# A change to a kernel

A Trainium2 kernel in raw Bass. Each change is traced through the code before it is run; then its result is given, and at the end why.

## The inputs

From the reference program:

~~~python
kernel_name = 'mk_xattn_seq_d2_seqx_r4_763e9c'
~~~

The reference program's inputs, by name, type and shape:

~~~text
x: float32 [4, 1024, 256]
ctx_1024: float32 [4, 154, 256]
L0_xattn_Wq: float32 [256, 256]
L0_xattn_Wk: float32 [256, 256]
L0_xattn_Wv: float32 [256, 256]
L1_xattn_W_Q: float32 [256, 1024]
L1_xattn_W_K: float32 [256, 1024]
L1_xattn_W_V: float32 [256, 1024]
L1_xattn_W_O: float32 [1024, 256]
L1_xattn_ln_gamma: float32 [256]
L1_xattn_ln_beta: float32 [256]
~~~

## The kernel

This version passes the check below. Parts that the changes do not touch are left out, as marked.

~~~python
import concourse.bass as bass
from concourse import mybir
from contextlib import ExitStack
F32 = mybir.dt.float32
F32R = mybir.dt.float32r
ALU = mybir.AluOpType
ACT = mybir.ActivationFunctionType
AX = mybir.AxisListType
P = 128
B, S, J, D = 4, 1024, 154, 256
H, DK = 16, 64
KD = D // P
JT = J - P
TR = 32
JP = P + TR
JW = 192
CH = 512
NT = CH // P
NC = B * S // CH
G = 4
HG = H // G
NS = G * NT
PAIR = 2 * DK
EPS = 1e-5
MASKED = -1.0e9
ZEROED, BLANKED = 6, 5
BANKS = 3
PLACES = ("first", "mid", "last")
KV_STEPS = ((2, 5, 9, 13), (2, 6, 10, 14))
CTX_STEP, X_STEP = 0, 1
PROJECT_STEPS = (7, 8)
NORM_STEPS = (4, 5)
def step_jobs(c, s):
    own, prev, nxt = 0 <= c < NC, 1 <= c <= NC, -1 <= c < NC - 1
    second = c % 2 == 1
    b = c // 2
    at = {place: [] for place in PLACES}
    if nxt and second and s == 0:
        at["mid"].append(("values0", b + 1))
        at["last"].append(("mix0", b + 1))
    if nxt:
        for kind, start in (("turn_y", 4), ("attend0", 3), ("turn_p0", 2), ("scores0", 1)):
            t, between = divmod(s - start, 2)
            if 0 <= t < NT and not between:
                at["mid"].append((kind, c + 1, t))
    if s % 2 == 0:
        g, pair = divmod(s // 2 - 2, 2)
        if g >= 0 and own:
            at["first"].append(("attend", c, g, pair))
        if g < 0 and prev:
            at["first"].append(("attend", c - 1, G + g, pair))
    else:
        g, pair = divmod((s + 5) // 2, 2)
        if g < G and own:
            at["first"].append(("queries", c, g, pair))
        if g >= G and nxt:
            at["first"].append(("queries", c + 1, g - G, pair))
    for half in range(2):
        g, r = divmod(s - PROJECT_STEPS[half], NT)
        if r == 0 and g >= 0 and own:
            at["last"].append(("project", c, g, half))
        if r == 0 and g < 0 and prev:
            at["last"].append(("project", c - 1, g + G, half))
    if s in KV_STEPS[second]:
        g = KV_STEPS[second].index(s)
        if second and nxt:
            at["last"].append(("keys", b + 1, g))
        if not second and own:
            at["last"].append(("values", b, g))
    return at
SETUP_JOBS = [("fold0",)]
BY_DVE_ALONE = ("attend0", "project")
def number_jobs():
    order = list(SETUP_JOBS)
    for c in range(-1, NC + 1):
        for s in range(NS):
            at = step_jobs(c, s)
            order += [job for place in PLACES for job in at[place]]
    return ({job: k for k, job in enumerate(order)},
            {job: k for k, job in enumerate(j for j in order if j[0] not in BY_DVE_ALONE)})
JOB, ACT_JOB = number_jobs()
def bank_of(job):
    return JOB[job] % BANKS
class Period:
    def __init__(self, c0, i=None):
        self.c, self.i = c0, i
    def at(self, count):
        base = count(self.c)
        if self.i is None:
            return base
        rise = count(self.c + 2) - base
        assert count(self.c + 4) == base + 2 * rise
        return base + self.i * rise if rise else base
    def moved(self, job, c):
        by = c - self.c
        if not by:
            return job
        if job[0] in ("keys", "values", "values0", "mix0"):
            by //= 2
        return (job[0], job[1] + by) + job[2:]
    def done(self, job):
        return self.at(lambda c: JOB[self.moved(job, c)] + 1)
    def done_act(self, job):
        return self.at(lambda c: ACT_JOB[self.moved(job, c)] + 1)
    @property
    def own(self):
        return 0 <= self.c < NC
    @property
    def next(self):
        return -1 <= self.c < NC - 1
    def scored(self, s):
        if s + 2 < NS:
            return (self.c, s + 2) if self.own else None
        return (self.c + 1, s + 2 - NS) if self.next else None
    def summed(self, s):
        if s + 1 < NS:
            return (self.c, s + 1) if self.own else None
        return (self.c + 1, s + 1 - NS) if self.next else None
    def splits_weights(self, s):
        second = self.c % 2 == 1
        if s + 1 in KV_STEPS[second] and (self.next if second else self.own):
            return KV_STEPS[second].index(s + 1)
        return None
    def splits_ctx(self, s):
        return s == CTX_STEP and self.c % 2 == 1 and self.next
    def splits_x(self, s):
        return s == X_STEP and self.next
def kv_job_before(c, w):
    b = c // 2
    if c % 2 == 1:
        return ("keys", b + 1, w - 1) if w else ("values", b, G - 1)
    return ("values", b, w - 1) if w else ("keys", b, G - 1)
def run_periods(engine, period):
    period(Period(-1))
    period(Period(0))
    with engine.Fori(0, (NC - 2) // 2) as i:
        period(Period(1, i))
        period(Period(2, i))
    period(Period(NC - 1))
    period(Period(NC))
def cross_attention(nc, xT, x, ctxT, wq0T, wk0T, wv0, wq, wk, wv, wo, gamma, beta, out):
    es = ExitStack()
    with es:
        def sb(name, shape, dt=F32):
            return es.enter_context(nc.sbuf_tensor(name, shape, dt))
        def sem(name):
            return es.enter_context(nc.semaphore(name))
        def split(name, shape):
            return sb(name + "_hi", shape, F32R), sb(name + "_lo", shape, F32R)
        xT_raw = sb("xT_raw", [P, KD, CH])
        x_rows = sb("x_rows", [P, NT, D])
        ctx_raw = sb("ctx_raw", [P, KD, JW])
        wkv_raw = sb("wkv_raw", [P, 2, KD, D])
        gamma_b = sb("gamma_b", [P, D])
        beta_b = sb("beta_b", [P, D])
        xs = split("xs", [P, KD, CH])
        ctx = split("ctx", [P, KD, JW])
        ctx_tail = split("ctx_tail", [P, KD, HG, TR])
        wkv = split("wkv", [P, KD, D])
# ... lines 160 to 202 left out
        def raw_tail(k):
            return ctx_raw[:, k, P:JP].unsqueeze(1).broadcast_to([P, HG, TR])
        score_bank = [es.enter_context(nc.psum_tensor(f"scores{n}", [P, 512], F32)) for n in range(BANKS)]
        job_bank = [es.enter_context(nc.psum_tensor(f"job{n}", [P, 512], F32)) for n in range(BANKS)]
        turned_main = es.enter_context(nc.psum_tensor("turned_main", [P, 512], F32))
        turned_tail = es.enter_context(nc.psum_tensor("turned_tail", [P, 512], F32))
        small_in = sem("small_in")
        ctx_in = sem("ctx_in")
        xT_in = sem("xT_in")
        x_rows_in = sem("x_rows_in")
        wkv_in = [sem("wkv_in0"), sem("wkv_in1")]
# ... lines 214 to 222 left out
        ctx_hi = sem("ctx_hi")
        ctx_lo = sem("ctx_lo")
        x_hi = sem("x_hi")
        x_lo = sem("x_lo")
        wkv_hi = sem("wkv_hi")
        wkv_lo = sem("wkv_lo")
        filled = sem("filled")
        act_part = sem("act_part")
        emptied = sem("emptied")
# ... lines 232 to 259 left out
        def _(sp):
            def ahead(value):
                return value if isinstance(value, int) else sp.snap(value)
            def period(per):
                c, second = per.c, per.c % 2 == 1
                w = wk_v if second else wv_v
                loads_kv = per.next if second else per.own
                place = {}
                if per.next:
                    place["x"] = ahead(per.at(lambda c: c + 2) % NC)
                if second and per.next:
                    place["ctx"] = ahead(per.at(lambda c: (c + 1) // 2 + 1) % B)
                if c >= 1:
                    place["out"] = [ahead(per.at(lambda c: 2 * (c - 1) + half)) for half in range(2)]
                for s in range(NS):
                    if s == 0 and loads_kv:
                        for g in range(2):
                            if c >= 0:
                                sp.wait_ge(wkv_lo, per.at(lambda c: G * (c + 1) - 2 + g + 1))
                            sp.dma_start(wkv_raw[:, g, :, :], w[g]).then_inc(wkv_in[g], 16)
                    if s == CTX_STEP + 1 and second and per.next:
                        sp.wait_ge(ctx_lo, per.at(lambda c: (c + 1) // 2 + 1))
                        sp.dma_start(ctx_raw[:, :, 0:J], ctx_v[place["ctx"]]).then_inc(ctx_in, 16)
                    if s == X_STEP + 1 and per.next:
                        sp.wait_ge(x_lo, per.at(lambda c: c + 2))
                        sp.dma_start(xT_raw[:, :, :], xT_v[place["x"]]).then_inc(xT_in, 16)
                    if s == 11 and per.next:
                        sp.wait_ge(emptied, per.done(("attend0", c + 1, NT - 1)))
                        sp.dma_start(x_rows[:, :, :], x_v[place["x"]]).then_inc(x_rows_in, 16)
                    g = per.splits_weights(s)
                    if g is not None and g < 2:
                        sp.wait_ge(wkv_lo, per.at(lambda c: G * (c + 1) + g + 1))
                        sp.dma_start(wkv_raw[:, g, :, :], w[g + 2]).then_inc(wkv_in[g], 16)
                    for half in range(2):
                        if c >= 1 and s == NORM_STEPS[half] + 2:
                            sp.wait_ge(shifted, per.at(lambda c: 2 * (c - 1) + half + 1))
                            sp.dma_start(out_v[place["out"][half]],
                                         normed[:, half, :, :]).then_inc(normed_free[half], 16)
                    if c == -1 and s == 1:
                        sp.dma_start(wq_raw, wq.rearrange("(k p) n -> p k n", p=P)).then_inc(wq_in, 16)
                        sp.dma_start(wo_raw, wo.rearrange("(k p) n -> p k n", p=P)).then_inc(wo_in, 16)
                if c == -1:
                    sp.dma_start(gamma_b[:, :], gamma.partition_broadcast(P)).then_inc(affine_in, 16)
                    sp.dma_start(beta_b[:, :], beta.partition_broadcast(P)).then_inc(affine_in, 16)
            for dst, src in ((wk0_raw, wk0T), (wq0_raw, wq0T), (wv0_raw, wv0)):
                sp.dma_start(dst, src.rearrange("(k p) n -> p k n", p=P)).then_inc(small_in, 16)
            sp.wait_ge(zeroed, 1)
            sp.dma_start(ctx_raw[:, :, 0:J], ctx_v[0]).then_inc(ctx_in, 16)
            sp.dma_start(xT_raw[:, :, :], xT_v[0]).then_inc(xT_in, 16)
            sp.dma_start(x_rows[:, :, :], x_v[0]).then_inc(x_rows_in, 16)
            run_periods(sp, period)
            for half in range(2):
                sp.wait_ge(normed_free[half], 16 * NC + 1)
            sp.wait_ge(xT_in, 16 * (NC + 1))
            sp.wait_ge(x_rows_in, 16 * (NC + 1))
            sp.wait_ge(ctx_in, 16 * (B + 1))
        @block.gpsimd
        def _(pool):
            for half in range(2):
                pool.memset(normed[:, half, :, :], 0.0).then_inc(normed_free[half], 1)
            pool.memset(probs[:, :, :], 0.0).then_inc(blanked, 1)
            for blank in (*v_tail, *keys):
                pool.memset(blank[:, :, :].bitcast(F32), 0.0).then_inc(blanked, 1)
            pool.wait_ge(zeroed, 3)
            pool.affine_select(out=ident[:, :], in_=ident[:, :], compare_op=ALU.not_equal, fill=1.0,
                               base=0, pattern=[[-1, P]], channel_multiplier=1).then_inc(shaped, 1)
            for t in range(2):
                pool.affine_select(out=mask[:, t, :], in_=mask[:, t, :], compare_op=ALU.is_ge,
                                   fill=MASKED, base=t * P, pattern=[[-1, J]],
                                   channel_multiplier=1).then_inc(shaped, 1)
            def affine(per, half):
                k = per.at(lambda c: 2 * (c - 1) + half + 1)
                pool.wait_ge(centred, k)
                pool.tensor_tensor(normed[:, half, :, :], normed[:, half, :, :],
                                   gamma_b[:, :].unsqueeze(1).broadcast_to([P, 2, D]), ALU.mult)\
                    .then_inc(scaled, 1)
                pool.wait_ge(scaled, k)
                pool.tensor_tensor(normed[:, half, :, :], normed[:, half, :, :],
                                   beta_b[:, :].unsqueeze(1).broadcast_to([P, 2, D]), ALU.add)\
                    .then_inc(shifted, 1)
            def period(per):
                for s in range(NS):
                    at = per.summed(s)
                    if at:
                        c1, s1 = at
                        by = c1 - per.c
                        t = s1 % NT
                        pool.wait_ge(inv_ready, per.at(lambda c: NS * (c + by) + s1 + 1))
                        if c1 > 0 or s1 >= 2:
                            pool.wait_ge(turned, per.at(lambda c: NS * (c + by) + s1 - 1))
                        o = HG * P
                        for dst, first, keys_in in ((probs[:, s1 % 2, 0:o], 0, P), (probs[:, s1 % 2, o:], P, JT)):
                            dst = dst.rearrange("p (h j) -> p h j", h=HG)[:, :, 0:keys_in]
                            last = pool.tensor_tensor(
                                dst, exps[:, s1 % 2, :, first:first + keys_in],
                                inv_sums[:, t, :].unsqueeze(2).broadcast_to([P, HG, keys_in]), ALU.mult)
                        last.then_inc(probs_ready, 1)
                    for half in range(2):
                        if per.c >= 1 and s == NORM_STEPS[half]:
                            pool.wait_ge(var_ready, per.at(lambda c: 2 * (c - 1) + half + 1))
                            pool.tensor_tensor(rstd[:, half, :], var_eps[:, half, :], minus_half[:, :],
                                               ALU.pow).then_inc(rstd_ready, 1)
                        if per.c >= 1 and s == NORM_STEPS[half] + 1:
                            if per.c == 1 and half == 0:
                                pool.wait_ge(affine_in, 32)
                            affine(per, half)
            run_periods(pool, period)
        @block.scalar
        def _(act):
            def copy(dst, src, scale=1.0):
                return act.activation(dst, src, ACT.Copy, scale=scale)
            def job(per, job, bank):
                kind = job[0]
                if kind in BY_DVE_ALONE:
                    return
                if kind != "scores0":
                    act.wait_ge(filled, per.done(job))
                if kind == "fold0":
                    last = copy(fold[0][:, :, :], bank[:, :].rearrange("p (k n) -> p k n", k=KD), 1.0 / 16)
                elif kind == "mix0":
                    last = copy(mix[0][:, :, :], bank[:, 0:2 * JW].rearrange("p (k n) -> p k n", k=KD))
                elif kind == "values0":
                    copy(v0[0][:, :], bank[:, 0:D])
                    last = copy(v0_tail[0:TR, :], bank[0:TR, D:2 * D])
                elif kind == "scores0":
                    t = job[2]
                    act.wait_ge(max0_ready, per.at(lambda c: NT * (c + 1) + t + 1))
                    last = act.activation(exps0[:, t % 2, :], bank[:, 0:J], ACT.Exp,
                                          bias=neg_max0[:, t % 2:t % 2 + 1],
                                          accum_out=sums0[:, t % 2:t % 2 + 1])
                elif kind == "turn_p0":
                    last = copy(pt0[0][:, :], bank[:, 0:2 * P])
                elif kind == "turn_y":
                    t, par = job[2], job[1] % 2
                    last = copy(yT[0][:, par, :, t * P:(t + 1) * P],
                                bank[:, 0:2 * P].rearrange("p (k n) -> p k n", k=KD))
                elif kind == "queries":
                    last = copy(qT[0][:, job[2] % 2, job[3], :], bank[:, :])
                elif kind == "attend":
                    last = copy(cT[0][:, job[2] % 2, job[3], :], bank[:, :])
                elif kind == "values":
                    g = job[2]
                    copy(v_main[:, g * D:(g + 1) * D], bank[:, 0:D])
                    for q in range(HG):
                        o = (q % 2) * DK
                        last = copy(v_tail[0][q * TR:(q + 1) * TR, g, o:o + DK],
                                    bank[q * TR:(q + 1) * TR, D + q * DK:D + (q + 1) * DK])
                elif kind == "keys":
                    g = job[2]
                    src = bank[:, 0:2 * JW].rearrange("p (k n) -> p k n", k=2)
                    for a in range(2):
                        r = slice(a * DK, (a + 1) * DK)
                        last = copy(keys[0][r, 2 * g:2 * g + 2, a * J:(a + 1) * J], src[r, :, 0:J], 1.0 / 8)
                last.then_inc(act_part, 1)
            def jobs(per, s, place):
                for j in step_jobs(per.c, s)[place]:
                    job(per, j, job_bank[bank_of(j)])
            def period(per):
                for s in range(NS):
                    c, g, t = per.c, s // NT, s % NT
                    if c == -1 and s == 2:
                        act.wait_ge(blanked, BLANKED)
                    if c == -1 and s in (4, 12):
                        w, raw = (wq_s, wq_raw) if s == 4 else (wo_s, wo_raw)
                        act.wait_ge(wq_in if s == 4 else wo_in, 16)
                        copy(w[0][:, :, :].rearrange("p k n -> p (k n)"), raw).then_inc(setup_hi, 1)
                    w = per.splits_weights(s)
                    if w is not None:
                        if kv_job_before(c, w) in JOB:
                            act.wait_ge(filled, per.done(kv_job_before(c, w)))
                        act.wait_ge(wkv_in[w % 2], per.at(lambda c: 16 * (2 * (c + 1) + w // 2 + 1)))
                        copy(wkv[0][:, :, :], wkv_raw[:, w % 2, :, :]).then_inc(wkv_hi, 1)
                    if per.splits_ctx(s):
                        act.wait_ge(ctx_in, per.at(lambda c: 16 * ((c + 1) // 2 + 1)))
                        copy(ctx[0][:, :, :], ctx_raw[:, :, :])
                        for k in range(KD):
                            last = copy(ctx_tail[0][:, k, :, :], raw_tail(k))
                        last.then_inc(ctx_hi, 1)
                    if per.splits_x(s):
                        act.wait_ge(xT_in, per.at(lambda c: 16 * (c + 2)))
                        copy(xs[0][:, :, :], xT_raw[:, :, :]).then_inc(x_hi, 1)
                    jobs(per, s, "first")
                    if per.own:
                        act.wait_ge(turned, per.at(lambda c: NS * c + s + 1))
                        if c == 0 and s == 0:
                            act.wait_ge(setup_lo, 5)
                        if t == 0:
                            over = ("attend", c, g - 2, 1) if g >= 2 else ("attend", c - 1, g + 2, 1)
                            if over in JOB:
                                act.wait_ge(filled, per.done(over))
                        copy(pt_main[:, g % 2, :, t * P:(t + 1) * P],
                             turned_main[:, :].rearrange("p (h n) -> p h n", h=HG)).then_inc(main_out, 1)
                        if t == NT - 1:
                            over = ("attend", c, g - 1, 1) if g >= 1 else ("attend", c - 1, G - 1, 1)
                            if over in JOB:
                                act.wait_ge(filled, per.done(over))
                            copy(pt_tail[0][:, :], turned_tail[:, :]).then_inc(tail_hi, 1)
                    jobs(per, s, "mid")
                    if per.scored(s):
                        c1, s1 = per.scored(s)
                        by = c1 - c
                        t1 = s1 % NT
                        for pair in range(2):
                            u = 2 * s1 + pair
                            if pair == 0 and (c1 > 0 or s1 >= 2):
                                act.wait_ge(probs_ready, per.at(lambda c: NS * (c + by) + s1 - 1))
                            act.wait_ge(max_ready, per.at(lambda c: 2 * NS * (c + by) + u + 1))
                            for a in range(2):
                                h = 2 * pair + a
                                last = act.activation(
                                    exps[:, s1 % 2, h, :], score_bank[u % BANKS][:, a * J:(a + 1) * J],
                                    ACT.Exp, bias=neg_max[:, t1, h:h + 1], accum_out=sums[:, t1, h:h + 1])
                            last.then_inc(exp_ready, 1)
                    jobs(per, s, "last")
            act.wait_ge(small_in, 48)
            for dst, src in ((wk0_s[0], wk0_raw), (wq0_s[0], wq0_raw), (wv0_s[0][:, :, :], wv0_raw)):
                copy(dst, src).then_inc(setup_hi, 1)
            for j in SETUP_JOBS:
                job(Period(-1), j, job_bank[bank_of(j)])
            run_periods(act, period)
        @block.vector
        def _(dve):
            def lo(dst, whole, hi):
                return dve.tensor_tensor(dst, whole, hi.bitcast(F32), ALU.subtract)
            def lo_scaled(dst, whole, scale, hi):
                return dve.scalar_tensor_tensor(dst, whole, scale, hi.bitcast(F32), ALU.mult, ALU.subtract)
            def finish_scores0(per, s):
                for j in step_jobs(per.c, s)["mid"]:
                    if j[0] == "scores0":
                        t = j[2] % 2
# ... lines 490 to 492 left out
                        dve.tensor_scalar(probs0[:, t, 0:P], exps0[:, t, 0:P], inv_sums0[:, t:t + 1],
                                          None, ALU.mult)
                        dve.tensor_scalar(
                            probs0[:, t, P:].rearrange("p (r j) -> p r j", j=TR)[:, :, 0:JT],
                            exps0[:, t, P:J].unsqueeze(1).broadcast_to([P, P // TR, JT]),
                            inv_sums0[:, t:t + 1], None, ALU.mult).then_inc(emptied, 1)
            def job(per, job, bank):
                kind = job[0]
                if kind in BY_DVE_ALONE or kind == "scores0":
                    dve.wait_ge(filled, per.done(job))
                else:
                    dve.wait_ge(act_part, per.done_act(job))
# ... lines 505 to 558 left out
            def tile_stats(per, half):
                dve.wait_ge(emptied, per.done(("project", per.c - 1, G - 1, half)))
                for t in range(2):
                    last = dve.bn_stats(stats[:, half, t, :], acc[:, 2 * half + t, :])
                last.then_inc(stats_ready, 1)
            def moments(per, half):
                for t in range(2):
                    last = dve.bn_aggr(mean_var[:, half, t, :], stats[:, half, t, :])
                last.then_inc(moments_ready, 1)
                dve.wait_ge(moments_ready, per.at(lambda c: 2 * (c - 1) + half + 1))
                dve.tensor_scalar(var_eps[:, half, :], mean_var[:, half, :, 1], EPS, None, ALU.add)\
                   .then_inc(var_ready, 1)
            def centre(per, half):
                dve.wait_ge(rstd_ready, per.at(lambda c: 2 * (c - 1) + half + 1))
                dve.wait_ge(normed_free[half], per.at(lambda c: 16 * (c - 1) + 1))
                for t in range(2):
                    last = dve.tensor_scalar(normed[:, half, t, :], acc[:, 2 * half + t, :],
                                             mean_var[:, half, t, 0:1], rstd[:, half, t:t + 1],
                                             ALU.subtract, ALU.mult)
                last.then_inc(centred, 1)
            def jobs(per, s, place):
                for j in step_jobs(per.c, s)[place]:
                    job(per, j, job_bank[bank_of(j)])
            def period(per):
                for s in range(NS):
                    c, g, t = per.c, s // NT, s % NT
                    if per.summed(s):
                        c1, s1 = per.summed(s)
                        by, t1 = c1 - c, s1 % NT
                        dve.wait_ge(exp_ready, per.at(lambda c: 2 * (NS * (c + by) + s1 + 1)))
                        dve.reciprocal(inv_sums[:, t1, :], sums[:, t1, :]).then_inc(inv_ready, 1)
                    if c == -1 and s == 2:
                        dve.wait_ge(blanked, BLANKED)
                    if c == -1 and s in (4, 12):
                        w, raw = (wq_s, wq_raw) if s == 4 else (wo_s, wo_raw)
                        dve.wait_ge(setup_hi, 4 if s == 4 else 5)
                        lo(w[1][:, :, :].rearrange("p k n -> p (k n)"), raw,
                           w[0][:, :, :].rearrange("p k n -> p (k n)")).then_inc(setup_lo, 1)
                    w = per.splits_weights(s)
                    if w is not None:
                        dve.wait_ge(wkv_hi, per.at(lambda c: G * (c + 1) + w + 1))
                        lo(wkv[1][:, :, :], wkv_raw[:, w % 2, :, :], wkv[0][:, :, :]).then_inc(wkv_lo, 1)
                    if per.splits_ctx(s):
                        dve.wait_ge(ctx_hi, per.at(lambda c: (c + 1) // 2 + 1))
                        lo(ctx[1][:, :, :], ctx_raw[:, :, :], ctx[0][:, :, :])
                        for k in range(KD):
                            last = lo(ctx_tail[1][:, k, :, :], raw_tail(k), ctx_tail[0][:, k, :, :])
                        last.then_inc(ctx_lo, 1)
                    if per.splits_x(s):
                        dve.wait_ge(x_hi, per.at(lambda c: c + 2))
                        lo(xs[1][:, :, :], xT_raw[:, :, :], xs[0][:, :, :]).then_inc(x_lo, 1)
                    for half in range(2):
                        if c >= 1 and s == NORM_STEPS[half]:
                            tile_stats(per, half)
                            dve.wait_ge(stats_ready, per.at(lambda c: 2 * (c - 1) + half + 1))
                    jobs(per, s, "first")
                    for half in range(2):
                        if c >= 1 and s == NORM_STEPS[half]:
                            moments(per, half)
                        if c >= 1 and s == NORM_STEPS[half] + 1:
                            centre(per, half)
                    if per.own and t == NT - 1:
                        dve.wait_ge(tail_hi, per.at(lambda c: G * c + g + 1))
                        lo(pt_tail[1][:, :], turned_tail[:, :], pt_tail[0][:, :]).then_inc(tail_lo, 1)
                    jobs(per, s, "mid")
                    if per.scored(s):
                        c1, s1 = per.scored(s)
                        by, t1 = c1 - c, s1 % NT
                        for pair in range(2):
                            u = 2 * s1 + pair
                            two = score_bank[u % BANKS][:, 0:2 * J].rearrange("p (h j) -> p h j", h=2)
                            dve.wait_ge(scores_ready, per.at(lambda c: 2 * NS * (c + by) + u + 1))
                            if c1 % 2 == 0 and t1 < 2:
                                if c1 == 0 and s1 == 0 and pair == 0:
                                    dve.wait_ge(shaped, 3)
                                dve.tensor_tensor(two, two, mask[:, t1, :].unsqueeze(1).broadcast_to([P, 2, J]),
                                                  ALU.add).then_inc(masked, 1)
                                dve.wait_ge(masked, per.at(
                                    lambda c: 4 * G * ((c + by) // 2) + 4 * (s1 // NT) + 2 * t1 + pair + 1))
                            dve.tensor_reduce(neg_max[:, t1, 2 * pair:2 * pair + 2], two, AX.X, ALU.max,
                                              negate=True).then_inc(max_ready, 1)
                    finish_scores0(per, s)
                    jobs(per, s, "last")
            dve.memset(ctx_raw[:, :, :], 0.0).then_inc(zeroed, 1)
            dve.memset(ident[:, :], 0.0).then_inc(zeroed, 1)
            dve.memset(mask[:, :, :], 0.0).then_inc(zeroed, 1)
            dve.memset(v0_tail[:, :].bitcast(F32), 0.0).then_inc(zeroed, 1)
            dve.memset(probs0[:, :, :], 0.0).then_inc(zeroed, 1)
            dve.memset(minus_half[:, :], -0.5).then_inc(zeroed, 1)
            for n, (dst, src, hi) in enumerate(((wk0_s[1], wk0_raw, wk0_s[0]), (wq0_s[1], wq0_raw, wq0_s[0]),
                                                (wv0_s[1][:, :, :], wv0_raw, wv0_s[0][:, :, :]))):
                dve.wait_ge(setup_hi, n + 1)
                lo(dst, src, hi).then_inc(setup_lo, 1)
            for j in SETUP_JOBS:
                job(Period(-1), j, job_bank[bank_of(j)])
            run_periods(dve, period)
        @block.tensor
        def _(pe):
            def product(dst, left, right, start=True, stop=True):
                n = len(left)
                for k in range(n):
                    (lh, ll), (rh, rl) = left[k], right[k]
                    for m, (a, b) in enumerate(((lh, rh), (lh, rl), (ll, rh))):
                        last = nc.tensor.matmul(dst, a, b, start=start and k == 0 and m == 0,
                                                stop=stop and k == n - 1 and m == 2,
                                                skip_group_check=not (start and stop))
                return last
            def tiles(pair, cols, *lead):
                return [tuple(part[(slice(None), *lead, k, cols)] for part in pair) for k in range(KD)]
            def job(per, job, bank):
                kind = job[0]
                if JOB[job] >= BANKS:
                    pe.wait_ge(emptied, per.at(lambda c: JOB[per.moved(job, c)] - BANKS + 1))
                if kind == "fold0":
                    pe.wait_ge(setup_lo, 2)
                    for k in range(KD):
                        last = product(bank[:, k * D:(k + 1) * D],
                                       [tuple(w[:, kk, k * P:(k + 1) * P] for w in wk0_s) for kk in range(KD)],
                                       [tuple(w[:, kk, :] for w in wq0_s) for kk in range(KD)])
                elif kind == "values0":
                    if per.c == -1:
                        pe.wait_ge(setup_lo, 3)
                    pe.wait_ge(ctx_lo, per.at(lambda c: (c + 1) // 2 + 1))
                    product(bank[:, 0:D], tiles(ctx, slice(0, P)), tiles(wv0_s, slice(0, D)))
                    last = product(bank[:, D:2 * D], [tuple(part[:, k, :, :].rearrange("p h j -> p (h j)") for part in ctx_tail) for k in range(KD)], tiles(wv0_s, slice(0, D)))
                elif kind == "mix0":
                    if per.c == -1:
                        pe.wait_ge(emptied, JOB[("fold0",)] + 1)
                    for k in range(KD):
                        last = product(bank[:, k * JW:(k + 1) * JW], tiles(fold, slice(k * P, (k + 1) * P)),
                                       tiles(ctx, slice(0, JW)))
                elif kind == "scores0":
                    t = job[2]
                    if t == 0:
                        pe.wait_ge(x_lo, per.at(lambda c: c + 2))
                        if job[1] % 2 == 0:
                            pe.wait_ge(emptied, per.done(("mix0", job[1] // 2)))
                    last = product(bank[:, 0:JW], tiles(xs, slice(t * P, (t + 1) * P)), tiles(mix, slice(0, JW)))
                elif kind == "turn_p0":
                    t = job[2]
                    pe.wait_ge(emptied, per.done(("scores0", job[1], t)))
                    if per.c == -1 and t == 0:
                        pe.wait_ge(shaped, 1)
                    nc.tensor.transpose(bank[:, 0:P], probs0[:, t % 2, 0:P], ident[:, :])
                    last = nc.tensor.transpose(bank[:, P:2 * P], probs0[:, t % 2, P:2 * P], ident[:, :])
                elif kind == "attend0":
                    pe.wait_ge(emptied, per.done(("turn_p0", job[1], job[2])))
                    dst = bank[:, 0:D]
                    product(dst, [(pt0[0][:, 0:P], pt0[1][:, 0:P])], [(v0[0][:, :], v0[1][:, :])], stop=False)
                    for part in range(2):
                        last = nc.tensor.matmul(dst, pt0[part][:, P:2 * P], v0_tail[:, :], start=False,
                                                stop=part == 1, skip_group_check=True)
                elif kind == "turn_y":
                    t, par = job[2], job[1] % 2
                    pe.wait_ge(emptied, per.done(("attend0", job[1], t)))
                    for k in range(KD):
                        last = nc.tensor.transpose(bank[:, k * P:(k + 1) * P],
                                                   y_rows[:, par, t, k * P:(k + 1) * P], ident[:, :])
                elif kind == "queries":
                    g, pair, par = job[2], job[3], job[1] % 2
                    if g == 0 and pair == 0:
                        if per.c == -1:
                            pe.wait_ge(setup_lo, 4)
                        pe.wait_ge(emptied, per.done(("turn_y", job[1], NT - 1)))
                    col = (2 * g + pair) * PAIR
                    last = product(bank[:, :], tiles(wq_s, slice(col, col + PAIR)),
                                   tiles(yT, slice(0, CH), par))
                elif kind in ("keys", "values"):
                    b, g = job[1], job[2]
                    pe.wait_ge(wkv_lo, per.at(lambda c: G * (c + 1) + g + 1))
                    if kind == "keys":
                        for pair in range(2):
                            last = product(bank[:, pair * JW:(pair + 1) * JW],
                                           tiles(wkv, slice(pair * PAIR, (pair + 1) * PAIR)),
                                           tiles(ctx, slice(0, JW)))
                    else:
                        product(bank[:, 0:D], tiles(ctx, slice(0, P)), tiles(wkv, slice(0, D)))
                        last = product(bank[:, D:2 * D], [tuple(part[:, k, :, :].rearrange("p h j -> p (h j)") for part in ctx_tail) for k in range(KD)], tiles(wkv, slice(0, D)))
                elif kind == "attend":
                    c, g, pair = job[1], job[2], job[3]
                    by = c - per.c
                    if pair == 0:
                        pe.wait_ge(main_out, per.at(lambda c: NS * (c + by) + NT * (g + 1)))
                        pe.wait_ge(tail_lo, per.at(lambda c: G * (c + by) + g + 1))
                        if c % 2 == 0:
                            pe.wait_ge(emptied, per.done(("values", c // 2, g)))
                    r = slice(pair * DK, (pair + 1) * DK)
                    product(bank[:, :], [(v_tail[0][r, g, :], v_tail[1][r, g, :])],
# ... lines 747 to 753 left out
                elif kind == "project":
                    c, g, half = job[1], job[2], job[3]
                    by = c - per.c
                    pe.wait_ge(emptied, per.done(("attend", c, g, 1)))
                    if c == 0 and g == 0 and half == 0:
                        pe.wait_ge(setup_lo, 5)
                    for t in range(2):
                        col = (2 * half + t) * P
                        last = product(bank[:, t * D:(t + 1) * D],
                                       [tuple(x[:, g % 2, pair, col:col + P] for x in cT) for pair in range(2)],
                                       [tuple(w[:, 2 * g + pair, :] for w in wo_s) for pair in range(2)])
                last.then_inc(filled, 1)
            def jobs(per, s, place):
                for j in step_jobs(per.c, s)[place]:
                    job(per, j, job_bank[bank_of(j)])
            def turn(per, s):
                g, t = s // NT, s % NT
                pe.wait_ge(probs_ready, per.at(lambda c: NS * c + s + 1))
                if per.c > 0 or s > 0:
                    pe.wait_ge(main_out, per.at(lambda c: NS * c + s))
                for h in range(HG):
                    nc.tensor.transpose(turned_main[:, h * P:(h + 1) * P], probs[:, s % 2, h * P:(h + 1) * P], ident[:, :])
                if t == 0 and (per.c > 0 or g > 0):
                    pe.wait_ge(tail_lo, per.at(lambda c: G * c + g))
                nc.tensor.transpose(turned_tail[:, t * P:(t + 1) * P], probs[:, s % 2, HG * P:], ident[:, :])\
                  .then_inc(turned, 1)
            def scores(per, s):
                c1, s1 = per.scored(s)
                by, g, t = c1 - per.c, s1 // NT, s1 % NT
                if t == 0:
                    pe.wait_ge(emptied, per.done(("queries", c1, g, 1)))
                    if c1 % 2 == 0:
                        pe.wait_ge(emptied, per.done(("keys", c1 // 2, g)))
                for pair in range(2):
                    u = 2 * s1 + pair
                    reuse = 2 if u < 2 else BANKS
                    if c1 > 0 or u >= BANKS:
                        pe.wait_ge(exp_ready, per.at(lambda c: 2 * NS * (c + by) + u - reuse + 1))
                    product(score_bank[u % BANKS][:, 0:2 * J],
                            [tuple(q[:, g % 2, pair, t * P:(t + 1) * P] for q in qT)],
                            [tuple(k[:, 2 * g + pair, :] for k in keys)]).then_inc(scores_ready, 1)
            def period(per):
                for s in range(NS):
                    jobs(per, s, "first")
                    if per.own:
                        turn(per, s)
                    jobs(per, s, "mid")
                    if per.scored(s):
                        scores(per, s)
                    jobs(per, s, "last")
            pe.wait_ge(zeroed, ZEROED)
            for j in SETUP_JOBS:
                job(Period(-1), j, job_bank[bank_of(j)])
            run_periods(pe, period)
_NAMES = ("xT", "x", "ctxT", "wq0T", "wk0T", "wv0", "wq", "wk", "wv", "wo", "gamma", "beta")
def kernel(**inputs):
# ... lines 810 to 822 left out
    for name in _NAMES:
        a = np.ascontiguousarray(layouts[name])
        arrays[name + "_dram"] = a
        args.append(nc.dram_tensor(name + "_dram", a.shape, mybir.dt.from_np(a.dtype), kind="ExternalInput").ap())
    args.append(nc.dram_tensor("out_dram", (B * S, D), F32, kind="ExternalOutput").ap())
# ... lines 828 to 831 left out
~~~

## The check

Each version is built for the chip and then run in the instruction-level simulator with its race detector on. The run must end, and the outputs must be finite and agree with the reference within bounds. A version can fail by a data race, a semaphore race, a deadlock, NaN or inf, wrong values, a read of memory that it has not written, or a refusal by the build. The simulator fills memory that was never written with NaN and refuses most reads of bytes that still belong to an earlier tile. The race detector takes semaphore waits and drains, with what follows from them, as order. Queue order serves between TensorE's matmuls and transposes, except in the row-tile case below; on another engine it does not order a compute instruction's write after an earlier compute instruction's read, whatever the distance. It also counts as data races, when nothing orders them, two engines on one PSUM bank and 32-partition quadrant, reads included; two matmuls from different row tiles of one tiling mode into one bank and quadrant; and two Pool instructions in which different Q7 cores both read or both write the same 16 partitions, the cores being counted from each operand's start partition. A wait on an engine's compute instruction covers its earlier compute instructions. Most reads of SBUF or PSUM bytes last written under another tensor's name are refused, padding included.

## Change 1, to the kernel above

~~~diff
--- before.py
+++ after.py
@@ -27,17 +27,18 @@
 BANKS = 3
 PLACES = ("first", "mid", "last")
 KV_STEPS = ((2, 5, 9, 13), (2, 6, 10, 14))
-CTX_STEP, X_STEP = 0, 1
+CTX_STEP, X_STEP = 0, 0
 PROJECT_STEPS = (7, 8)
-NORM_STEPS = (4, 5)
+NORM_STEPS = (4, 6)
 def step_jobs(c, s):
     own, prev, nxt = 0 <= c < NC, 1 <= c <= NC, -1 <= c < NC - 1
     second = c % 2 == 1
     b = c // 2
     at = {place: [] for place in PLACES}
     if nxt and second and s == 0:
-        at["mid"].append(("values0", b + 1))
         at["last"].append(("mix0", b + 1))
+    if nxt and second and s == 1:
+        at["last"].append(("values0", b + 1))
     if nxt:
         for kind, start in (("turn_y", 4), ("attend0", 3), ("turn_p0", 2), ("scores0", 1)):
             t, between = divmod(s - start, 2)
@@ -46,9 +47,9 @@
     if s % 2 == 0:
         g, pair = divmod(s // 2 - 2, 2)
         if g >= 0 and own:
-            at["first"].append(("attend", c, g, pair))
+            at["mid"].append(("attend", c, g, pair))
         if g < 0 and prev:
-            at["first"].append(("attend", c - 1, G + g, pair))
+            at["mid"].append(("attend", c - 1, G + g, pair))
     else:
         g, pair = divmod((s + 5) // 2, 2)
         if g < G and own:
@@ -327,6 +328,8 @@
                 pool.affine_select(out=mask[:, t, :], in_=mask[:, t, :], compare_op=ALU.is_ge,
                                    fill=MASKED, base=t * P, pattern=[[-1, J]],
                                    channel_multiplier=1).then_inc(shaped, 1)
+            def lo(dst, whole, hi):
+                return pool.tensor_tensor(dst, whole, hi.bitcast(F32), ALU.subtract)
             def affine(per, half):
                 k = per.at(lambda c: 2 * (c - 1) + half + 1)
                 pool.wait_ge(centred, k)
@@ -339,6 +342,13 @@
                     .then_inc(shifted, 1)
             def period(per):
                 for s in range(NS):
+                    if per.splits_x(s):
+                        pool.wait_ge(xT_in, per.at(lambda c: 16 * (c + 2)))
+                    w = per.splits_weights(s)
+                    if w is not None:
+                        if kv_job_before(per.c, w) in JOB:
+                            pool.wait_ge(filled, per.done(kv_job_before(per.c, w)))
+                        pool.wait_ge(wkv_in[w % 2], per.at(lambda c: 16 * (2 * (c + 1) + w // 2 + 1)))
                     at = per.summed(s)
                     if at:
                         c1, s1 = at
@@ -354,6 +364,14 @@
                                 dst, exps[:, s1 % 2, :, first:first + keys_in],
                                 inv_sums[:, t, :].unsqueeze(2).broadcast_to([P, HG, keys_in]), ALU.mult)
                         last.then_inc(probs_ready, 1)
+                    if per.splits_x(s):
+                        pool.tensor_copy(xs[0][:, :, :], xT_raw[:, :, :]).then_inc(x_hi, 1)
+                        pool.wait_ge(x_hi, per.at(lambda c: c + 2))
+                        lo(xs[1][:, :, :], xT_raw[:, :, :], xs[0][:, :, :]).then_inc(x_lo, 1)
+                    if w is not None:
+                        pool.tensor_copy(wkv[0][:, :, :], wkv_raw[:, w % 2, :, :]).then_inc(wkv_hi, 1)
+                        pool.wait_ge(wkv_hi, per.at(lambda c: G * (c + 1) + w + 1))
+                        lo(wkv[1][:, :, :], wkv_raw[:, w % 2, :, :], wkv[0][:, :, :]).then_inc(wkv_lo, 1)
                     for half in range(2):
                         if per.c >= 1 and s == NORM_STEPS[half]:
                             pool.wait_ge(var_ready, per.at(lambda c: 2 * (c - 1) + half + 1))
@@ -423,21 +441,12 @@
                         w, raw = (wq_s, wq_raw) if s == 4 else (wo_s, wo_raw)
                         act.wait_ge(wq_in if s == 4 else wo_in, 16)
                         copy(w[0][:, :, :].rearrange("p k n -> p (k n)"), raw).then_inc(setup_hi, 1)
-                    w = per.splits_weights(s)
-                    if w is not None:
-                        if kv_job_before(c, w) in JOB:
-                            act.wait_ge(filled, per.done(kv_job_before(c, w)))
-                        act.wait_ge(wkv_in[w % 2], per.at(lambda c: 16 * (2 * (c + 1) + w // 2 + 1)))
-                        copy(wkv[0][:, :, :], wkv_raw[:, w % 2, :, :]).then_inc(wkv_hi, 1)
                     if per.splits_ctx(s):
                         act.wait_ge(ctx_in, per.at(lambda c: 16 * ((c + 1) // 2 + 1)))
                         copy(ctx[0][:, :, :], ctx_raw[:, :, :])
                         for k in range(KD):
                             last = copy(ctx_tail[0][:, k, :, :], raw_tail(k))
                         last.then_inc(ctx_hi, 1)
-                    if per.splits_x(s):
-                        act.wait_ge(xT_in, per.at(lambda c: 16 * (c + 2)))
-                        copy(xs[0][:, :, :], xT_raw[:, :, :]).then_inc(x_hi, 1)
                     jobs(per, s, "first")
                     if per.own:
                         act.wait_ge(turned, per.at(lambda c: NS * c + s + 1))
@@ -594,33 +603,27 @@
                         dve.wait_ge(setup_hi, 4 if s == 4 else 5)
                         lo(w[1][:, :, :].rearrange("p k n -> p (k n)"), raw,
                            w[0][:, :, :].rearrange("p k n -> p (k n)")).then_inc(setup_lo, 1)
-                    w = per.splits_weights(s)
-                    if w is not None:
-                        dve.wait_ge(wkv_hi, per.at(lambda c: G * (c + 1) + w + 1))
-                        lo(wkv[1][:, :, :], wkv_raw[:, w % 2, :, :], wkv[0][:, :, :]).then_inc(wkv_lo, 1)
                     if per.splits_ctx(s):
                         dve.wait_ge(ctx_hi, per.at(lambda c: (c + 1) // 2 + 1))
                         lo(ctx[1][:, :, :], ctx_raw[:, :, :], ctx[0][:, :, :])
                         for k in range(KD):
                             last = lo(ctx_tail[1][:, k, :, :], raw_tail(k), ctx_tail[0][:, k, :, :])
                         last.then_inc(ctx_lo, 1)
-                    if per.splits_x(s):
-                        dve.wait_ge(x_hi, per.at(lambda c: c + 2))
-                        lo(xs[1][:, :, :], xT_raw[:, :, :], xs[0][:, :, :]).then_inc(x_lo, 1)
                     for half in range(2):
                         if c >= 1 and s == NORM_STEPS[half]:
                             tile_stats(per, half)
                             dve.wait_ge(stats_ready, per.at(lambda c: 2 * (c - 1) + half + 1))
                     jobs(per, s, "first")
                     for half in range(2):
-                        if c >= 1 and s == NORM_STEPS[half]:
-                            moments(per, half)
                         if c >= 1 and s == NORM_STEPS[half] + 1:
                             centre(per, half)
                     if per.own and t == NT - 1:
                         dve.wait_ge(tail_hi, per.at(lambda c: G * c + g + 1))
                         lo(pt_tail[1][:, :], turned_tail[:, :], pt_tail[0][:, :]).then_inc(tail_lo, 1)
                     jobs(per, s, "mid")
+                    for half in range(2):
+                        if c >= 1 and s == NORM_STEPS[half]:
+                            moments(per, half)
                     if per.scored(s):
                         c1, s1 = per.scored(s)
                         by, t1 = c1 - c, s1 % NT
@@ -678,12 +681,12 @@
                 elif kind == "values0":
                     if per.c == -1:
                         pe.wait_ge(setup_lo, 3)
-                    pe.wait_ge(ctx_lo, per.at(lambda c: (c + 1) // 2 + 1))
                     product(bank[:, 0:D], tiles(ctx, slice(0, P)), tiles(wv0_s, slice(0, D)))
                     last = product(bank[:, D:2 * D], [tuple(part[:, k, :, :].rearrange("p h j -> p (h j)") for part in ctx_tail) for k in range(KD)], tiles(wv0_s, slice(0, D)))
                 elif kind == "mix0":
                     if per.c == -1:
                         pe.wait_ge(emptied, JOB[("fold0",)] + 1)
+                    pe.wait_ge(ctx_lo, per.at(lambda c: (c + 1) // 2 + 1))
                     for k in range(KD):
                         last = product(bank[:, k * JW:(k + 1) * JW], tiles(fold, slice(k * P, (k + 1) * P)),
                                        tiles(ctx, slice(0, JW)))
~~~

### Trace

1. Hunks in order.
 - `X_STEP` goes 1 to 0, `NORM_STEPS` (4,5) to (4,6). `mix0` stays in "last" of step 0, `values0` moves from "mid" of step 0 to "last" of step 1, and `attend` moves from "first" to "mid". This renumbers JOB, ACT_JOB and the job banks.
 - Pool gains `lo`, waits on `xT_in`, `filled` and `wkv_in`, and the splits of `xs` and `wkv`. It now increments `x_hi`, `x_lo`, `wkv_hi`, `wkv_lo`.
 - ACT loses both hi copies with their waits. DVE loses both lo subtractions with their waits. `moments` moves behind the "mid" jobs.
 - PE: the `ctx_lo` wait moves from `values0` to `mix0`.
 - Left out in part: `finish_scores0`, `job`, `kernel`, and the allocations holding `wk0_s`, `wq_raw` and their like. No guess is made about them.

2. Does renumbering break `bank_of` inside `Fori`? The set of jobs is unchanged. Two periods hold 32 (turn_y, attend0, turn_p0, scores0) + 16 attend + 16 queries + 16 project + 8 keys and values + `mix0` + `values0` = 90, divisible by 3. Banks repeat and `rise` stays uniform. At the start fold0=0, mix0=1, scores0(0,0)=2, values0=3; values0 waits `emptied` ≥ 1, the release of fold0's bank. Closed.

3. `emptied` must rise in JOB order, yet `scores0` increments it only in `finish_scores0`. Could an `attend` now overtake it in "mid"? `scores0` runs at s=1,3,5,7 and `attend` at even s only. In even steps "mid" is turn_y, turn_p0, attend; in odd steps attend0, scores0. The order survives.

4. `ctx_lo`. `mix0` at s=0 is now the first PE reader of the new `ctx`. It carries the wait `(c + 1) // 2 + 1`. `values0` follows on the same queue, behind that wait. It also reads `ctx_tail`, whose lo part carries the very `ctx_lo` increment. Is `v0` ready for attend0 at s=3? attend0 waits `emptied` of turn_p0 (s=2), which DVE passes after values0 at s=1. The old `v0` is protected by ACT's wait on `filled` of values0, which covers the earlier attend0 matmuls. Closed.

5. `attend` after `turn`. attend(c,0,0) is at s=4, attend(c,0,1) at 6, attend(c,3,1) at step 2 of period c+1. ACT overwrites `pt_tail[0]` at s=3 after `filled` of attend(c-1,3,1), issued at s=2 mid; at s=7 after attend(c,0,1) from s=6. For `pt_main`, s=8 needs attend(c,0,1) from s=6 and s=4 needs attend(c-1,3,1) from s=2. No target lies later than its waiter. PE's turn(s) waits `main_out` NS*c+s, ACT's previous step, and precedes the attend, so no circle forms. project(c,0,0) at s=7 last still follows attend at 6 mid.

6. New Pool split of `xs`: who orders the overwrite after PE's `scores0` reads, with ACT's job waits gone from this path? Those reads end at s=7 of the previous period. For c≥1 at s=0, s1=1, so Pool first waits `turned` ≥ NS*c, the turn at s=15 of period c-1, later on PE than s=7. For c=0 that wait is skipped (`c1 > 0 or s1 >= 2` is false). Pool's earlier wait in period -1, s=13, w=3, is `filled` of ("keys",0,2), a PE job at s=10 behind scores0(0,3). Closed also for the first trip.
 For c=-1 there is no earlier printed use of `xs`.

7. Pool reading its own copy: the Trainium skill's GPSIMD page warns that consecutive Pool instructions do not synchronise the Q7 cores. Here `pool.wait_ge(x_hi, ... c + 2)` stands between copy and subtraction, and `wkv_hi` likewise. Counts: c=-1 gives x_hi=1, c=0 gives 2; wkv w=0 at c=-1 gives 1, w=3 gives 4. One incrementer remains for each.
 The next overwrite of `xs[0]` after Pool's own lo read is ordered by x_lo to SP, its DMA, then `xT_in`.

8. `wkv`. Pool repeats `filled` of `kv_job_before`. At c=-1, w=0 names ("values",-1,3), not in JOB: first use. At c=0, w=0 (s=1) waits keys(0,3) from step 14 of period -1. These jobs waited `wkv_lo`, so the same wait also orders Pool's earlier reads of `wkv[0]`. Raw reload: SP waits `wkv_lo`, which covers copy and subtraction. Counts on `wkv_in` are unchanged.

9. SP timing. `xT_raw` reload is at s=1 after x_lo ≥ c+2, incremented by Pool at s=0. In period -1, SP passes the `ctx_lo` ≥ 1 wait before the `wq_raw` and `wo_raw` loads, and DVE's ctx split follows its set-up subtractions and fold0. Thus the removed DVE increment of `wkv_lo` is not the only line ordering those loads.

10. Norm. project(c-1,3,1) is at s=4, stats for half 1 at 6, centre at 7, Pool affine at 7, SP's store at 8. Circle? Pool's pow at s=6 waits `var_ready`, which DVE now posts after its "mid" jobs of step 6. Those need PE's turn(6), whose probs Pool wrote at s=5. No circle.
 DVE's centre at 7 then waits `rstd_ready` from Pool step 6; affine at 7 waits `centred`. Open.

11. `acc` half 1: centre reads it at s=7, and project(c,0,1) rewrites it at s=8 last. Queue order on DVE does not order a write after a read, so is there a wait? After centre, DVE posts `max_ready` for step 9 (s=7, scored). ACT waits it before its exps, and DVE at the top of s=8 waits `exp_ready` 2*(NS*c+10), the exps of step 9. That covers centre. For c=NC there is no own project. Half 0 keeps 5 against 7. Closed.

12. Pool legality: `tensor_copy` and subtraction are SBUF to SBUF over 128 partitions, no PSUM. The F32R output on Pool is the one new dtype use; the Trainium skill does not say how Pool rounds to it. Nothing printed forbids it.

13. Removed ACT waits: ACT's ctx overwrite at odd s=0 follows its own `filled` wait for values(b,3), step 13 before. DVE's ctx lo follows `ctx_hi`. No order is lost.

14. Weighing: no printed line yields a cycle or an unordered pair. The riskiest new access is Pool's write of `xs` in period 0, closed by Pool's `pool.wait_ge(filled, per.done(kv_job_before(per.c, w)))` at step 13 of period -1. What remains uncertain is the unseen aliasing of set-up views and Pool's F32R rounding. The forecast is a pass.

Verdict before the run: it passes the check (chance of passing: 74 in 100).

### Result

The version passed the check.

## Why change 1 passed

A near version failed with a data race:

~~~text
RaceCondition: Single-core race (core 0)
READ(ctx_hi) without proper synchronization with prior op WRITE(ctx_hi) which is Activation instruction #5, but this READ is only synchronized with Activation instructions through #4.
Prior Instruction I-790 : ACT Activation wait:S[ctx_in]>=16 out=[dt.float32r@ctx_hi_set:[[384, 128], [1, 384]]] in=[dt.float32@ctx_raw_set:[[384, 128], [1, 384]], 0, 1, 0] func=ActivationFunctionType.Copy 
[cut]
~~~

From that version to this one:

~~~diff
--- before.py
+++ after.py
@@ -682,5 +682,4 @@
                     if per.c == -1:
                         pe.wait_ge(setup_lo, 3)
-                    pe.wait_ge(ctx_lo, per.at(lambda c: (c + 1) // 2 + 1))
                     product(bank[:, 0:D], tiles(ctx, slice(0, P)), tiles(wv0_s, slice(0, D)))
                     last = product(bank[:, D:2 * D], [tuple(part[:, k, :, :].rearrange("p h j -> p (h j)") for part in ctx_tail) for k in range(KD)], tiles(wv0_s, slice(0, D)))
@@ -688,4 +687,5 @@
                     if per.c == -1:
                         pe.wait_ge(emptied, JOB[("fold0",)] + 1)
+                    pe.wait_ge(ctx_lo, per.at(lambda c: (c + 1) // 2 + 1))
                     for k in range(KD):
                         last = product(bank[:, k * JW:(k + 1) * JW], tiles(fold, slice(k * P, (k + 1) * P)),
~~~

The place most easily broken is the first PE read of a freshly split `ctx`. `step_jobs` here puts `mix0` in "last" of step 0 and `values0` in "last" of step 1, so `mix0` reads `ctx` first. The line that keeps it right is `pe.wait_ge(ctx_lo, per.at(lambda c: (c + 1) // 2 + 1))` in `mix0`. DVE posts `ctx_lo` after waiting for ACT's `ctx_hi`, so it covers both engines' writes. `values0` follows on the PE queue and inherits that order.

The near version kept the wait in `values0`, one step too late. Its message fits by count. ACT's first instructions are three set-up copies, the `fold0` copy as #4, then the copy into `ctx[0]` as #5, waiting `ctx_in` 16, the value for c = -1. At c = -1 `mix0` waits `emptied` for `fold0`; through DVE's `act_part` wait that reaches only #4. The cut message names no reader; it is likely a `mix0` matmul.

In the kernel before the change, `values0` ran in "mid" of step 0, ahead of `mix0`, so its wait covered both.

The deciding rule, that a read needs a chain of waits or drains reaching the write's completion, comes from the check and the message. The Trainium skill's overview agrees that engines synchronize only through semaphores. A chip was not run.

The trace in hindsight. Step 4 decided it: `mix0` is "the first PE reader of the new `ctx`" and "carries the wait", with `values0` behind it. Step 14 instead named Pool's write of `xs` as riskiest, which the near run does not bear on.

The recount agrees on 90 jobs per two periods, keys(0,2) at step 10 and `exp_ready` at 2*(NS*c+10).

Step 11 rested on left-out DVE lines for where `project` writes `acc`. Step 14's aliasing doubt was a guess about unseen allocations.

In the simulator the pass settles the norm chain that step 10 left open, step 12's doubt about Pool writing F32R, and the aliasing doubt. Pool's F32R rounding on a chip: not run.

To carry over. When a change swaps the order of two jobs that read one buffer, check that the producer's wait sits in whichever job now reads first on that queue. In particular, count how far the first reader's remaining waits reach in the first period.
